# A change to a kernel

A Trainium2 kernel in Tile. Each change is traced through the code before it is run; then its result is given, and at the end why.

## The inputs

From the reference program:

~~~python
kernel_name = 'mk_seq_postln_d1_jaxref_r4_92fd38'
_drawn_inputs = setup_inputs
def setup_inputs(seed: int=0):
    np.random.seed(seed)
    _w = jnp.asarray
    def _L0_attn_setup():
        import jax, jax.numpy as jnp
        import numpy as np
        EMBED_DIM = 256
        PROJ_DIM = 64
        key = jax.random.key(seed)
        kx, kq, kk = jax.random.split(key, 3)
        x = jax.random.normal(kx, (8, 1024, EMBED_DIM), dtype=jnp.float32)
        scale = 1.0 / PROJ_DIM ** 0.5
        q_proj = jax.random.normal(kq, (EMBED_DIM, PROJ_DIM), dtype=jnp.float32) * scale
        k_proj = jax.random.normal(kk, (EMBED_DIM, PROJ_DIM), dtype=jnp.float32) * scale
        return {'x': x, 'q_proj': q_proj, 'k_proj': k_proj}
    _L0_attn_in = _L0_attn_setup()
    def _L0_ffn_setup():
        import jax, jax.numpy as jnp
        import numpy as np
        B, S, D, H, E, F, K = (2, 256, 256, 16, 8, 1024, 2)
        EPS = 1e-05
        def _layernorm(x, g, b):
            mu = jnp.mean(x, axis=-1, keepdims=True)
            var = jnp.mean(jnp.square(x - mu), axis=-1, keepdims=True)
            return (x - mu) * jax.lax.rsqrt(var + EPS) * g + b
        key = jax.random.key(seed)
        ks = jax.random.split(key, 12)
        w = lambda k, shape: jax.random.normal(k, shape, dtype=jnp.float32) * 0.02
        return {'x': jax.random.normal(ks[0], (B, S, D), dtype=jnp.float32), 'ln1_g': jnp.ones((D,), jnp.float32), 'ln1_b': jnp.zeros((D,), jnp.float32), 'ln2_g': jnp.ones((D,), jnp.float32), 'ln2_b': jnp.zeros((D,), jnp.float32), 'Wq': w(ks[1], (D, D)), 'Wk': w(ks[2], (D, D)), 'Wv': w(ks[3], (D, D)), 'Wo': w(ks[4], (D, D)), 'Wg': w(ks[5], (D, E)), 'W1': w(ks[6], (E, D, F)), 'b1': jnp.zeros((E, F), jnp.float32), 'W2': w(ks[7], (E, F, D)), 'b2': jnp.zeros((E, D), jnp.float32)}
    _L0_ffn_in = _L0_ffn_setup()
    _d = {'L0_attn_x': _L0_attn_in['x'], 'L0_attn_q_proj': _L0_attn_in['q_proj'], 'L0_attn_k_proj': _L0_attn_in['k_proj'], 'L0_ffn_ln1_g': _L0_ffn_in['ln1_g'], 'L0_ffn_ln1_b': _L0_ffn_in['ln1_b'], 'L0_ffn_ln2_g': _L0_ffn_in['ln2_g'], 'L0_ffn_ln2_b': _L0_ffn_in['ln2_b'], 'L0_ffn_Wq': _L0_ffn_in['Wq'], 'L0_ffn_Wk': _L0_ffn_in['Wk'], 'L0_ffn_Wv': _L0_ffn_in['Wv'], 'L0_ffn_Wo': _L0_ffn_in['Wo'], 'L0_ffn_Wg': _L0_ffn_in['Wg'], 'L0_ffn_W1': _L0_ffn_in['W1'], 'L0_ffn_b1': _L0_ffn_in['b1'], 'L0_ffn_W2': _L0_ffn_in['W2'], 'L0_ffn_b2': _L0_ffn_in['b2']}
    _x0 = _d['L0_attn_x']
    _d['L0_attn_x'] = jax.random.normal(jax.random.fold_in(jax.random.key(seed), 1), (1, 4096, 256), dtype=_x0.dtype)
    del _x0
    return _d
def setup_inputs(seed=0):
    import zlib
    import numpy as np
    out = dict(_drawn_inputs(seed))
    spreads = {'L0_ffn_ln1_g': (1.0, 0.6),
     'L0_ffn_ln1_b': (0.0, 0.8),
     'L0_ffn_ln2_g': (1.0, 0.6),
     'L0_ffn_ln2_b': (0.0, 0.409),
     'L0_ffn_b1': (0.0, 0.618),
     'L0_ffn_b2': (0.0, 0.1)}
    factors = {'L0_ffn_Wq': 8.0, 'L0_ffn_Wk': 8.0}
    for name, (base, spread) in spreads.items():
        noise = np.random.default_rng([zlib.crc32(name.encode()), seed]).standard_normal(out[name].shape)
        drawn = base * np.exp(spread * noise) if base else spread * noise
        out[name] = jnp.asarray(drawn.astype(out[name].dtype))
    for name, factor in factors.items():
        out[name] = (out[name] * factor).astype(out[name].dtype)
    return out
~~~

## The kernel

This version passes the check below. Parts that the changes do not touch are left out, as marked.

~~~python
from collections import deque
from contextlib import ExitStack
import concourse.bass as bass
import concourse.tile as tile
from concourse import mybir
from concourse.bass import ds
from concourse.masks import make_identity
from concourse._compat import with_exitstack
F32 = mybir.dt.float32
F16 = mybir.dt.float16
I32 = mybir.dt.int32
U32 = mybir.dt.uint32
AF = mybir.ActivationFunctionType
ALU = mybir.AluOpType
AX = mybir.AxisListType
# ... lines 16 to 38 left out
):
    nc = tc.nc
    P = 128
    N, D = x.shape
    NT = N // P
    CH = 512
    NC = N // CH
    TPC = CH // P
    H, DH = 16, 16
    NP = H // 2
    NG = 4
    E = wg.shape[1]
    F = w1.shape[2]
    FT = F // P
    KD = D // P
    LR = q_proj.shape[1]
    EPS = 1e-5
    MS = 32768.0
    VW = DH + 1
    BLK = 256
# ... lines 59 to 65 stand in the diff
    qh_d = dram.tile([2, P, N], F16, name="qh_d")
    ql_d = dram.tile([2, P, N], F16, name="ql_d")
    kh_d = dram.tile([2, P, N], F16, name="kh_d")
    kl_d = dram.tile([2, P, N], F16, name="kl_d")
    x2_d = dram.tile([N, D], F32, name="x2_d")
    list_d = dram.tile([NLIST, 1], I32, name="list_d")
    y_d = dram.tile([2 * N, D], F32, name="y_d")
    w1s_d = dram.tile([E, 2, P, KD, F], F16, name="w1s_d")
    w2s_d = dram.tile([E, 2, P, FT, D], F16, name="w2s_d")
    sc_d = dram.tile([E, P, KD + FT], F32, name="sc_d")
    ident = cp.tile([P, P], F32, name="ident")
    make_identity(nc, ident)
    ident16 = cp.tile([P, P], F16, name="ident16")
    nc.vector.tensor_copy(ident16, ident)
# ... lines 80 to 95 left out
    lnp = cp.tile([P, 4, KD], F32, name="lnp")
    wo_sb = cp.tile([P, KD, D], F32, name="wo_sb")
    wg_sb = cp.tile([P, KD, E], F32, name="wg_sb")
    wts = cp.tile([P, NT, 2], F32, name="wts")
    mainst = ExitStack()
    mp = mainst.enter_context(tc.tile_pool(name="mp", bufs=1))
    xs = cp.tile([P, NT, D], F32, name="xs")
    ks = mp.tile([P, NP, N], F16, name="ks")
    vs = mp.tile([P, NT, H * VW + 16], F32, name="vs")
    qsz = [mp.tile([P, 4, CH], F16, name=f"qsz{i}") for i in range(4)]
# ... lines 106 to 108 left out
    czero = mp.tile([2, CH], F16, name="czero")
    nc.vector.memset(czero, 0.0)
    smp = mainst.enter_context(tc.tile_pool(name="smp", bufs=2))
    ps1st = ExitStack()
    def rstd(dst, var):
# ... lines 114 to 128 stand in the diff
    nc.vector.memset(ckst, 0.0)
    nc.vector.memset(ckst[0:2, :], 1.0)
    nc.vector.memset(ckst[0:1, :], MS)
    qkp = wp.tile([P, KD, 2 * LR], F32, name="qkp")
    wq_sb = wp.tile([P, KD, D], F32, name="wq_sb")
    wk_sb = wp.tile([P, KD, D], F32, name="wk_sb")
    wv_sb = wp.tile([P, KD, D], F32, name="wv_sb")
    for t, src in ((qkp[:, :, :LR], q_proj), (qkp[:, :, LR:], k_proj)):
        nc.sync.dma_start(t, src.rearrange("(c p) n -> p c n", p=P))
    for c in range(NC):
        nc.sync.dma_start(
            xs[:, c * TPC : (c + 1) * TPC, :],
            x[c * CH : (c + 1) * CH, :].rearrange("(j p) d -> p j d", p=P),
        )
    for t, src in ((wq_sb, wq), (wk_sb, wk), (wv_sb, wv), (wo_sb, wo), (wg_sb, wg)):
        nc.sync.dma_start(t, src.rearrange("(c p) n -> p c n", p=P))
    for hd in range(2):
        for p in range(NP):
            nc.sync.dma_start(
                ks[64 * hd + 48 : 64 * hd + 64, p, :].rearrange("r (c n) -> r c n", n=CH),
                ckst.unsqueeze(1).to_broadcast([16, N // CH, CH]),
            )
    for i, t in enumerate((ln1_g, ln1_b, ln2_g, ln2_b)):
        nc.sync.dma_start(lnp[:, i, :], t)
    qkT = wp.tile([P, N], F32, name="qkT")
    kv_sb = wp.tile([LR, D + 1], F32, name="kv_sb")
    nc.vector.memset(kv_sb[:, D : D + 1], 1.0)
# ... lines 156 to 163 stand in the diff
                for j in range(TPC):
                    nc.tensor.transpose(
                        pt[:, j * P : (j + 1) * P], xs[:, c * TPC + j, kt * P : (kt + 1) * P], ident
                    )
                if kt == 0:
                    nc.vector.tensor_copy(xT[:, kt, :], pt)
                else:
                    nc.scalar.copy(xT[:, kt, :], pt)
            pq = a1p.tile([P, CH], F32, name="pq")
            for kt in range(KD):
                nc.tensor.matmul(pq, qkp[:, kt, :], xT[:, kt, :], start=(kt == 0), stop=(kt == KD - 1))
            nc.scalar.activation(qkT[:, c * CH : (c + 1) * CH], pq, AF.Exp)
            pk = a1p.tile([P, TPC, LR], F32, name="pk", bufs=1)
            for j in range(TPC):
                t = c * TPC + j
                nc.tensor.transpose(pk[:, j, :], qkT[LR:, t * P : (t + 1) * P], ident[LR:, LR:])
            kpr = a1.tile([P, TPC, LR], F32, name="kpr")
            nc.vector.tensor_copy(kpr, pk)
            for j in range(TPC):
                nc.tensor.matmul(
                    pkv, kpr[:, j, :], xs[:, c * TPC + j, :],
# ... lines 185 to 213 stand in the diff
    a2pst = ExitStack()
    a2p = a2pst.enter_context(tc.tile_pool(name="a2p", bufs=1, space=PSUM))
    def load_q(G):
        qc, g = divmod(G, NG)
        dst = qsz[G % 4].rearrange("p (a b) n -> p a b n", b=2)
        for hd in range(2):
            for r0, src in ((0, qh_d), (16, ql_d), (32, qh_d)):
                nc.sync.dma_start(
                    dst[64 * hd + r0 : 64 * hd + r0 + 16, :, hd, :],
                    src[hd, 32 * g : 32 * g + 32, qc * CH : (qc + 1) * CH].rearrange(
# ... lines 224 to 226 left out
            nc.sync.dma_start(
                dst[64 * hd + 48 : 64 * hd + 50, :, hd, :],
                czero.unsqueeze(1).to_broadcast([2, 2, CH]),
            )
    mxs = {}
    def s1_tile(G, hq, kc):
        hl, qt = divmod(hq, TPC)
        if G not in mxs:
            mxs[G] = smp.tile([P, 16, 8], F32, name="mx")
        pr = 2 * (G % NG) + hl // 2
        s1 = ps1.tile([P, CH], F32, name="s1")
        nc.tensor.matmul(
            s1, qsz[G % 4][:, hl, qt * P : (qt + 1) * P], ks[:, pr, kc * CH : (kc + 1) * CH],
            start=True, stop=True,
        )
        nc.vector.tensor_reduce(mxs[G][:, hq, kc : kc + 1], s1, AX.X, ALU.max)
    fst = {}
    def front_a(c):
        xc = xs[:, c * TPC : (c + 1) * TPC, :]
        f = fst[c] = {
            "mv": a2.tile([P, 2, TPC, 2], F32, name="mv", bufs=3),
            "rs": a2.tile([P, 2, TPC], F32, name="rs", bufs=3),
            "nb": a2.tile([P, 2, TPC], F32, name="nb", bufs=3),
            "bs": a2.tile([P, 2, TPC, 6], F32, name="bs", bufs=3),
# ... lines 251 to 274 left out
    def norm(f, i, dst, src):
        rs, nb = f["rs"][:, i, :], f["nb"][:, i, :]
        nc.vector.scalar_tensor_tensor(nb, f["mv"][:, i, :, 0], -1.0, rs, ALU.mult, ALU.mult)
# ... lines 278 to 281 left out
    def front_b(c):
        xc = xs[:, c * TPC : (c + 1) * TPC, :]
# ... lines 284 to 292 left out
        f["xh"] = a2.tile([P, TPC, D], F32, name="xh")
        norm(f, 1, f["xh"], xc)
        yield
    def front_t(c):
        xh = fst.pop(c)["xh"]
        hT = a2.tile([P, KD, CH], F32, name="hT")
        hTs[c] = hT
        for kt in range(KD):
# ... lines 301 to 307 left out
    def back(c):
        hT = hTs.pop(c)
        for w, scale, hi_d, lo_d in ((wk_sb, kscale, kh_d, kl_d), (wq_sb, qscale, qh_d, ql_d)):
            for hd in range(2):
# ... lines 312 to 318 left out
                lo = stg.tile([P, CH], F16, name="lo")
# ... lines 320 to 337 left out
        for i in range(2):
            pv = a2p.tile([P, 2, D], F32, name="pp", bufs=3)
# ... lines 340 to 345 left out
            for j in range(2):
                nc.scalar.copy(
# ... lines 348 to 350 left out
            yield
    hTs = {}
    NS1 = NGRP * 32 * 4
    att = ExitStack()
# ... lines 355 to 361 stand in the diff
            nc.vector.tensor_reduce(
                mm.rearrange("p (q b) a -> p a b q", b=2),
                mx.rearrange("p (a b q) k -> p a b q k", a=2, b=2), AX.X, ALU.max,
            )
            pk = smp.tile([P, 2 * TPC, 2, 2], F16, name="pkm")
            res = smp.tile([P, 2 * TPC, 2], F32, name="resm")
            nc.vector.tensor_scalar(pk[:, :, 0, :], mm, -1.0 / MS, None, ALU.mult)
            nc.vector.scalar_tensor_tensor(res, pk[:, :, 0, :], MS, mm, ALU.mult, ALU.add)
            nc.vector.tensor_scalar(pk[:, :, 1, :], res, -1.0, None, ALU.mult)
            yield
            bank = misc()
            pm = bank.bitcast(F16)
# ... lines 374 to 377 left out
            st = smp.tile([8, CH], F16, name="mst")
            nc.scalar.copy(st, pm[:8, :CH])
            msc = dram.tile([8, CH], F16, name="msc", bufs=2)
            nc.sync.dma_start(msc, st)
            dst = qsz[G % 4].rearrange("p (a b) n -> p a b n", b=2)
            for hd in range(2):
                nc.sync.dma_start(
                    dst[64 * hd + 48 : 64 * hd + 50, :, hd, :],
# ... lines 386 to 391 stand in the diff
        chain = deque()
        def run_fill():
# ... lines 394 to 404 stand in the diff
                "B": front_b(i - 1) if 1 <= i <= NC else iter(()),
                "T": front_t(i - 2) if 2 <= i < NC + 2 else iter(()),
                "K": back(i - 2) if 2 <= i < NC + 2 else iter(()),
            }
            s1q = deque((hq, i - 3) for hq in range(16)) if i >= 3 else deque()
            for n, step in enumerate("TABKAKBAKKBKK"):
                next(gen[step], None)
                for _ in range(1 + (n in (0, 5, 9))):
                    if s1q:
# ... lines 414 to 426 stand in the diff
            run_fill()
        pha.close()
        pp = att.enter_context(tc.tile_pool(name="pp", bufs=10))
        cx = att.enter_context(tc.tile_pool(name="cx", bufs=2))
        pts = {}
        ctxs = {}
        def emit_s2(T, j):
            G, kt = divmod(T, 32)
            pr = 2 * (G % NG) + j // 2
            r0 = 64 * (j % 2)
            s2 = ps2.tile([P, CH], F32, name="s2")
            nc.tensor.matmul(
                s2, ks[r0 : r0 + 50, pr, kt * P : (kt + 1) * P], qsz[G % 4][r0 : r0 + 50, j, :],
                start=True, stop=True,
            )
            p = pp.tile([P, CH], F32, name="p")
            nc.scalar.activation(p, s2, AF.Exp)
            pts[T, j] = p
        def emit_av(T):
            if T < 0:
                return
            G, kt = divmod(T, 32)
            bank = banks[G % 2]
            for j in range(4):
                h = 4 * (G % NG) + j
                nc.tensor.matmul(
                    bank[32 * j : 32 * j + 32, :], vs[:, kt, h * VW : h * VW + 32], pts.pop((T, j)),
                    start=(kt == 0), stop=(kt == 31), tile_position=(0, 32 * j),
                )
            if kt == 31:
                avs = cx.tile([P, CH], F32, name="avs", bufs=1)
                nc.scalar.copy(avs, bank)
                chain.append(ctx_gen(G, avs))
                if G % NG == NG - 1:
                    chain.append(chunk_gen(G // NG))
        def ctx_gen(G, avs):
            qc, g = divmod(G, NG)
            yield
            if g == 0:
                ctxs[qc] = cx.tile([P, TPC, D], F32, name="ctxs")
            bank = misc()
            for qt in range(TPC):
                nc.tensor.transpose(bank[:, qt * P : (qt + 1) * P], avs[:, qt * P : (qt + 1) * P], ident)
            pt = bank.rearrange("p (a c) -> p a c", c=32)
            rc = cx.tile([P, 16], F32, name="rc")
            nc.vector.reciprocal(rc, pt[:, :, DH])
            dst = ctxs[qc][:, :, g * 64 : g * 64 + 64].rearrange("p q (h d) -> p q h d", d=DH)
            for qt in range(TPC):
                nc.vector.tensor_tensor(
                    dst[:, qt], pt[:, 4 * qt : 4 * qt + 4, :DH],
# ... lines 477 to 551 stand in the diff
            pr = cx.tile([P, TPC, E], F32, name="pr")
            nc.scalar.activation(pr, lg, AF.Exp)
            yield
            nc.vector.tensor_reduce(s4, pr, AX.X, ALU.add)
            nc.vector.reciprocal(s4, s4)
            nc.vector.tensor_tensor(pr, pr, s4.unsqueeze(2).to_broadcast([P, TPC, E]), ALU.mult)
            m8 = cx.tile([P, TPC, 8], F32, name="m8")
            i8 = cx.tile([P, TPC, 8], U32, name="i8")
            for j in range(TPC):
                nc.vector.max_with_indices(m8[:, j, :], i8[:, j, :], pr[:, j, :])
            yield
            nc.vector.tensor_reduce(s4, m8[:, :, 0:2], AX.X, ALU.add)
            nc.vector.reciprocal(s4, s4)
            nc.vector.tensor_tensor(
                wts[:, qc * TPC : (qc + 1) * TPC, :], m8[:, :, 0:2],
                s4.unsqueeze(2).to_broadcast([P, TPC, 2]), ALU.mult,
# ... lines 568 to 576 left out
            bank = misc()
            Af = A.rearrange("p a e -> p (a e)")
            W = TPC * 2 * E
            nc.tensor.matmul(bank[:, :W], tri, Af, start=True, stop=True)
            nc.tensor.matmul(bank[:, W : 2 * W], ones, Af, start=True, stop=True)
            base = cx.tile([P, TPC * 2, E], F32, name="base")
            tot = bank[:, W : 2 * W].rearrange("p (a e) -> p a e", e=E)
            nc.vector.tensor_copy(base[:, 0, :], off)
            for a in range(1, TPC * 2):
                nc.vector.tensor_tensor(base[:, a, :], base[:, a - 1, :], tot[:, a - 1, :], ALU.add)
            nc.vector.tensor_tensor(off, base[:, TPC * 2 - 1, :], tot[:, TPC * 2 - 1, :], ALU.add)
            nc.vector.tensor_tensor(base, base, bank[:, :W].rearrange("p (a e) -> p a e", e=E), ALU.add)
            nc.vector.tensor_tensor(base, base, A, ALU.mult)
            sl = cx.tile([P, TPC * 2], F32, name="sl")
            nc.vector.tensor_reduce(sl, base, AX.X, ALU.add)
            sli = cx.tile([P, TPC * 2], I32, name="sli")
            nc.vector.tensor_copy(sli, sl)
            yield
            for j in range(TPC):
                for k in range(2):
                    a = 2 * j + k
                    nc.gpsimd.indirect_dma_start(
                        out=list_d, out_offset=bass.IndirectOffsetOnAxis(ap=sli[:, a : a + 1], axis=0),
                        in_=code[:, qc * TPC + j, k : k + 1], in_offset=None,
                    )
                yield
        def split_gen():
            for e in range(E):
                sc = cx.tile([P, KD + FT], F32, name="sc", bufs=1)
                dn = cx.tile([P, KD + FT], F32, name="dn", bufs=1)
                for u in range(4):
# ... lines 608 to 614 stand in the diff
                    else:
                        f0 = 4 * (u - KD)
                        nc.sync.dma_start(
                            wf.rearrange("p (c d) -> p c d", d=D),
# ... lines 619 to 642 stand in the diff
                    for part, t in ((0, hi), (1, lo)):
                        if u < KD:
                            nc.sync.dma_start(w1s_d[e, part, :, u, :], t)
                        else:
                            nc.sync.dma_start(
                                w2s_d[e, part, :, f0 : f0 + 4, :], t.rearrange("p (c d) -> p c d", d=D)
                            )
                    yield
                nc.sync.dma_start(sc_d[e], sc)
                yield
        bg = split_gen()
        padt = cx.tile([P, NLIST // P], I32, name="padt", bufs=1)
        nc.vector.memset(padt, PAD_CODE)
        nc.sync.dma_start(list_d.rearrange("(p n) o -> p (n o)", p=P), padt)
        NSTEP = NGRP * 32
        for T in range(NSTEP + 2):
            cur[0] = T
            emit_av(T - 2)
            def s1():
                nonlocal s1i
                if s1i < NS1:
                    emit_s1(s1i)
                    s1i += 1
                    if s1i % 128 == 0:
                        mgens.append(m_gen(s1i // 128 - 1))
# ... lines 668 to 674 left out
                emit_s2(T, 2)
                emit_s2(T, 3)
            s1()
            run_fill()
            if T >= 32 and T % 2 == 0:
# ... lines 680 to 685 stand in the diff
    att.close()
    ps1st.close()
    mainst.close()
    NDB = NBLK - E
    eb = cp.tile([1, 2, NDB], I32, name="eb")
    with tc.tile_pool(name="pl", bufs=1) as pl:
        cnt = pl.tile([1, E], F32, name="cnt")
        nc.vector.scalar_tensor_tensor(cnt, iota8[0:1, :], -float(N), off[0:1, :], ALU.mult, ALU.add)
        ci = pl.tile([1, E], I32, name="ci")
        nc.vector.tensor_scalar(ci, cnt, float(BLK - 1), None, ALU.add)
        nc.vector.tensor_scalar(ci, ci, BLK.bit_length() - 1, None, ALU.logical_shift_right)
        nb = pl.tile([1, E], F32, name="nb")
        nc.vector.tensor_scalar(nb, ci, 1.0, 1.0, ALU.max, ALU.subtract)
        cum = pl.tile([1, E], F32, name="cum")
        nc.vector.tensor_copy(cum[:, 0:1], nb[:, 0:1])
        for e in range(1, E):
            nc.vector.tensor_tensor(cum[:, e : e + 1], cum[:, e - 1 : e], nb[:, e : e + 1], ALU.add)
        bi_i = pl.tile([1, NDB], I32, name="bi_i")
# ... lines 704 to 712 left out
        nc.vector.tensor_reduce(ef, le, AX.X, ALU.add)
        nc.vector.tensor_tensor(le, le, nb.unsqueeze(1).to_broadcast(sh), ALU.mult)
        ex = pl.tile([1, NDB], F32, name="ex")
        nc.vector.tensor_reduce(ex, le, AX.X, ALU.add)
        nc.vector.tensor_tensor(ex, bi, ex, ALU.subtract)
        nc.vector.tensor_scalar(ex, ex, 1.0, float(BLK), ALU.add, ALU.mult)
        dm = pl.tile([1, NDB], F32, name="dm")
        nc.vector.tensor_scalar(dm, ef, float(E) - 0.5, None, ALU.is_lt)
        nc.vector.tensor_tensor(ex, ex, dm, ALU.mult)
        row = pl.tile([1, NDB], F32, name="row")
        nc.vector.scalar_tensor_tensor(row, ef, float(N), ex, ALU.mult, ALU.add)
        nc.vector.tensor_copy(eb[:, 0, :], row)
        nc.vector.tensor_scalar(ef, ef, float(E - 1), None, ALU.min)
        nc.vector.tensor_copy(eb[:, 1, :], ef)
    with (
        tc.tile_pool(name="mo", bufs=2) as mo,
        tc.tile_pool(name="mop", bufs=2, space=PSUM) as mop,
        tc.manual_schedule(),
    ):
        blk = {}
        def moe_weights(b):
            s = blk[b] = {}
            if b < E:
                s["rows"], es = slice(b * N, b * N + BLK), slice(b, b + 1)
            else:
                i = b - E
                rrow = nc.sync.value_load(eb[0:1, 0, i : i + 1], min_val=0, max_val=E * N)
                re = nc.sync.value_load(eb[0:1, 1, i : i + 1], min_val=0, max_val=E - 1)
                s["rows"], es = ds(rrow, BLK), ds(re, 1)
            s["lt"] = mo.tile([P, 2], I32, name="lt", bufs=5)
            nc.sync.dma_start(s["lt"], list_d[s["rows"], :].rearrange("(p j) o -> p (j o)", j=2))
            s["sc"] = mo.tile([P, KD + FT], F32, name="sct", bufs=4)
            nc.sync.dma_start(s["sc"], sc_d[es].rearrange("o p f -> p (o f)"))
            s["b1"] = mo.tile([P, FT], F32, name="b1t", bufs=4)
            nc.sync.dma_start(s["b1"], b1[es].rearrange("o p f -> p (o f)"))
            s["b2"] = mo.tile([P, D], F32, name="b2t", bufs=4)
            nc.sync.dma_start(s["b2"], b2[es, :].to_broadcast([P, D]))
            for n, src in (("w1", w1s_d), ("w2", w2s_d)):
                s[n] = mo.tile([P, 2, 2048], F16, name=n + "t", bufs=3)
                nc.sync.dma_start(s[n], src[es].rearrange("o h p c f -> p (o h) (c f)"))
        def moe_gather(b):
            s = blk[b]
            gi = mo.tile([P, 2], I32, name="gi", bufs=3)
            nc.vector.tensor_scalar(gi, s["lt"], 1, None, ALU.logical_shift_right)
            nc.vector.tensor_scalar(gi, gi, N - 1, None, ALU.min)
            s["xg"] = mo.tile([P, 2, D], F32, name="xg", bufs=3)
            for j in range(2):
                nc.gpsimd.indirect_dma_start(
                    out=s["xg"][:, j, :], out_offset=None, in_=x2_d,
# ... lines 762 to 764 left out
            for i in range(2):
                nc.vector.tensor_tensor(s["gb"][:, i, :], lnp[:, 2 + i, :], s["sc"][:, :KD], ALU.mult)
        def moe_x(b):
            s = blk[b]
# ... lines 769 to 775 left out
            s["xh"] = mo.tile([P, KD, BLK], F16, name="xhi")
            s["xl"] = mo.tile([P, KD, BLK], F16, name="xlo")
            for kt in range(KD):
                for dst in (s["xh"], xf):
                    nc.scalar.activation(
                        dst[:, kt, :], pt[:, kt, :], AF.Identity,
                        bias=s["gb"][:, 1, kt : kt + 1], scale=s["gb"][:, 0, kt : kt + 1],
# ... lines 783 to 813 left out
        def moe_down(b):
            s = blk.pop(b)
            w = s["w2"].rearrange("p h (c d) -> p h c d", c=FT)
            py = mop.tile([P, 2, D], F32, name="py", bufs=2)
            for j in range(2):
                ops = [(hw, f, m) for f in range(FT) for hw, m in ((0, "hh"), (1, "hh"), (0, "hl"))]
                for n, (hw, f, m) in enumerate(ops):
# ... lines 821 to 824 left out
                    if n % 12 == 11:
                        yield
            yt = mo.tile([P, 2, D], F32, name="yt")
            nc.vector.tensor_tensor(yt, py, s["b2"].unsqueeze(1).to_broadcast([P, 2, D]), ALU.add)
            for j in range(2):
                nc.gpsimd.indirect_dma_start(
                    out=y_d, out_offset=bass.IndirectOffsetOnAxis(ap=s["lt"][:, j : j + 1], axis=0),
                    in_=yt[:, j, :], in_offset=None, bounds_check=2 * N - 1, oob_is_err=False,
                )
            yield
        moe_weights(0)
        moe_weights(1)
        moe_gather(0)
        moe_gather(1)
        moe_x(0)
        for b in range(NBLK + 1):
            if b + 2 < NBLK:
                moe_weights(b + 2)
                moe_gather(b + 2)
            up = moe_up(b) if b < NBLK else iter(())
            down = moe_down(b - 1) if b >= 1 else iter(())
            for n in range(5):
                next(up, None)
                if n == 1 and b + 1 < NBLK:
                    moe_x(b + 1)
                next(down, None)
    with tc.tile_pool(name="fin", bufs=3) as fin:
        for c in range(NC):
            yy = fin.tile([P, TPC, 2, D], F32, name="yy")
            nc.sync.dma_start(
                yy, y_d[2 * c * CH : 2 * (c + 1) * CH, :].rearrange("(j p k) d -> p j k d", p=P, k=2)
            )
            bs = fin.tile([P, TPC, 6], F32, name="bs3")
            mv = fin.tile([P, TPC, 2], F32, name="mv3")
            rs = fin.tile([P, TPC], F32, name="rs3")
            for j in range(TPC):
                t = c * TPC + j
                xt = xs[:, t, :]
                for k in range(2):
                    nc.vector.scalar_tensor_tensor(
                        xt, yy[:, j, k, :], wts[:, t, k : k + 1], xt, ALU.mult, ALU.add
                    )
                nc.vector.bn_stats(bs[:, j, :], xt)
                nc.vector.bn_aggr(mv[:, j, :], bs[:, j, :])
            rstd(rs, mv[:, :, 1])
            o = fin.tile([P, TPC, D], F32, name="o")
            for j in range(TPC):
                nc.vector.tensor_scalar(
                    o[:, j, :], xs[:, c * TPC + j, :], mv[:, j, 0:1], rs[:, j : j + 1], ALU.subtract, ALU.mult
                )
            nc.scalar.dma_start(out[c * CH : (c + 1) * CH, :].rearrange("(j p) d -> p j d", p=P), o)
_OUT_SHAPE = (4096, 256)
def _layouts(inputs):
    import numpy as _np
    a = {k: _np.asarray(v) for k, v in inputs.items()}
    def cols(v):
        return v.reshape(2, 128).T
    def heads(w):
# ... lines 883 to 903 left out
def kernel(**inputs):
# ... lines 905 to 910 left out
    for name, a in _layouts(inputs).items():
        arrays[f"in_{name}_dram"] = a
        args.append(
            nc.dram_tensor(f"in_{name}_dram", a.shape, _mybir.dt.from_np(a.dtype), kind="ExternalInput").ap()
        )
    args.append(nc.dram_tensor("out_0_dram", _OUT_SHAPE, F32, kind="ExternalOutput").ap())
# ... lines 917 to 920 left out
~~~

## The check

Each version is built for the chip and then run in the instruction-level simulator with its race detector on. The run must end, and the outputs must be finite and agree with the reference within bounds. A version can fail by a data race, a semaphore race, a deadlock, NaN or inf, wrong values, a read of memory that it has not written, or a refusal by the build. The simulator fills memory that was never written with NaN and refuses most reads of bytes that still belong to an earlier tile. Tile gives a tile its slot at its first write; tiles of one tag take their slots in the order in which the code first writes them, while other ready work may be reordered; a deadlock over slots is found when the kernel is built.

## Change 1, to the kernel above

~~~diff
--- before.py
+++ after.py
@@ -59,7 +59,7 @@
     NBLK = 2 * N // BLK + E - 1
     NLIST = E * N + BLK
     PAD_CODE = 4 * N - 1
-    LEAD = 7
+    LEAD = 8
     NGRP = NC * NG
     dram = ctx.enter_context(tc.tile_pool(name="dram", bufs=1, space=DRAM))
     cp = ctx.enter_context(tc.tile_pool(name="cp", bufs=1))
@@ -114,15 +114,12 @@
         n = var.shape[1]
         nc.vector.tensor_scalar(dst, var, EPS, None, ALU.add)
         nc.gpsimd.tensor_tensor(dst, dst, mhalf[:, :n], ALU.pow)
-    def half_exponent(pool, v, up, down):
-        n = v.shape[1]
-        ei = pool.tile([P, n], I32, name="ei", bufs=1)
-        nc.vector.tensor_scalar(ei, v.bitcast(I32), 23, None, ALU.logical_shift_right)
-        nc.vector.tensor_scalar(ei, ei, 127, None, ALU.add)
-        nc.vector.tensor_scalar(ei, ei, 1, None, ALU.logical_shift_right)
-        nc.vector.tensor_scalar(up.bitcast(I32), ei, 23, None, ALU.logical_shift_left)
-        nc.vector.tensor_scalar(ei, ei, -1, 254, ALU.mult, ALU.add)
-        nc.vector.tensor_scalar(down.bitcast(I32), ei, 23, None, ALU.logical_shift_left)
+    def half_exponent(v, up, down):
+        nc.vector.tensor_scalar(
+            up.bitcast(I32), v.bitcast(I32), 1, 0x3F800000, ALU.logical_shift_right, ALU.bitwise_and
+        )
+        nc.vector.tensor_scalar(up.bitcast(I32), up.bitcast(I32), 64 << 23, None, ALU.add)
+        nc.vector.tensor_scalar(down.bitcast(I32), up.bitcast(I32), -1, 254 << 23, ALU.mult, ALU.add)
     pha = ExitStack()
     wp = pha.enter_context(tc.tile_pool(name="wp", bufs=1))
     ckst = wp.tile([16, CH], F16, name="ckst")
@@ -156,8 +153,34 @@
     qscale = wp.tile([P, 2], F32, name="qscale")
     kscale = wp.tile([P, 2], F32, name="kscale")
     with tc.tile_pool(name="a1", bufs=2) as a1, tc.tile_pool(name="a1p", bufs=2, space=PSUM) as a1p:
+        def balance():
+            bnd = a1.tile([P, KD], F32, name="bnd", bufs=1)
+            bnd2 = a1.tile([P, KD], F32, name="bnd2", bufs=1)
+            nc.vector.scalar_tensor_tensor(bnd, lnp[:, 0, :], -1.0, lnp[:, 0, :], ALU.mult, ALU.max)
+            nc.vector.scalar_tensor_tensor(bnd2, lnp[:, 1, :], -1.0, lnp[:, 1, :], ALU.mult, ALU.max)
+            nc.vector.scalar_tensor_tensor(bnd, bnd, 16.0, bnd2, ALU.mult, ALU.add)
+            pb = a1p.tile([P, 4], F32, name="pb", bufs=1)
+            for i, w in enumerate((wq_sb, wk_sb)):
+                aw = a1.tile([P, KD, D], F32, name="aw", bufs=1)
+                nc.vector.scalar_tensor_tensor(aw, w, -1.0, w, ALU.mult, ALU.max)
+                for hd in range(2):
+                    for kt in range(KD):
+                        nc.tensor.matmul(
+                            pb[:, 2 * i + hd : 2 * i + hd + 1],
+                            aw[:, kt, hd * P : (hd + 1) * P], bnd[:, kt : kt + 1],
+                            start=(kt == 0), stop=(kt == KD - 1),
+                        )
+            bb = a1.tile([P, 4], F32, name="bb", bufs=1)
+            nc.vector.tensor_scalar(bb, pb, 1e-18, 1e18, ALU.max, ALU.min)
+            ratio = a1.tile([P, 2], F32, name="ratio", bufs=1)
+            nc.vector.reciprocal(ratio, bb[:, 0:2])
+            nc.vector.tensor_tensor(ratio, ratio, bb[:, 2:4], ALU.mult)
+            half_exponent(ratio, qscale, kscale)
+            nc.vector.tensor_scalar(qscale, qscale, 0.25, None, ALU.mult)
         pkv = a1p.tile([LR, D], F32, name="pkv", bufs=1)
         for c in range(NC):
+            if c == NC - 2:
+                balance()
             xT = a1.tile([P, KD, CH], F32, name="xT")
             for kt in range(KD):
                 pt = a1p.tile([P, CH], F32, name="pt")
@@ -185,29 +208,6 @@
                     start=(c == 0 and j == 0), stop=(c == NC - 1 and j == TPC - 1),
                 )
         nc.vector.tensor_copy(kv_sb[:, :D], pkv)
-        bnd = a1.tile([P, KD], F32, name="bnd", bufs=1)
-        bnd2 = a1.tile([P, KD], F32, name="bnd2", bufs=1)
-        nc.vector.scalar_tensor_tensor(bnd, lnp[:, 0, :], -1.0, lnp[:, 0, :], ALU.mult, ALU.max)
-        nc.vector.scalar_tensor_tensor(bnd2, lnp[:, 1, :], -1.0, lnp[:, 1, :], ALU.mult, ALU.max)
-        nc.vector.scalar_tensor_tensor(bnd, bnd, 16.0, bnd2, ALU.mult, ALU.add)
-        pb = a1p.tile([P, 4], F32, name="pb", bufs=1)
-        for i, w in enumerate((wq_sb, wk_sb)):
-            aw = a1.tile([P, KD, D], F32, name="aw", bufs=1)
-            nc.vector.scalar_tensor_tensor(aw, w, -1.0, w, ALU.mult, ALU.max)
-            for hd in range(2):
-                for kt in range(KD):
-                    nc.tensor.matmul(
-                        pb[:, 2 * i + hd : 2 * i + hd + 1],
-                        aw[:, kt, hd * P : (hd + 1) * P], bnd[:, kt : kt + 1],
-                        start=(kt == 0), stop=(kt == KD - 1),
-                    )
-        bb = a1.tile([P, 4], F32, name="bb", bufs=1)
-        nc.vector.tensor_scalar(bb, pb, 1e-18, 1e18, ALU.max, ALU.min)
-        ratio = a1.tile([P, 2], F32, name="ratio", bufs=1)
-        nc.vector.reciprocal(ratio, bb[:, 0:2])
-        nc.vector.tensor_tensor(ratio, ratio, bb[:, 2:4], ALU.mult)
-        half_exponent(a1, ratio, qscale, kscale)
-        nc.vector.tensor_scalar(qscale, qscale, 0.25, None, ALU.mult)
     stg = pha.enter_context(tc.tile_pool(name="stg", bufs=2))
     a2 = pha.enter_context(tc.tile_pool(name="a2", bufs=2))
     ps1 = ps1st.enter_context(tc.tile_pool(name="ps1", bufs=3, space=PSUM))
@@ -355,7 +355,8 @@
     with tc.manual_schedule():
         def emit_s1(i):
             G, r = divmod(i, 128)
-            s1_tile(G, *divmod(r, 8))
+            kc, hq = divmod(r, 16)
+            s1_tile(G, hq, kc)
         def m_gen(G):
             mx = mxs.pop(G)
             mm = smp.tile([P, 2 * TPC, 2], F32, name="mm")
@@ -386,6 +387,7 @@
                     msc[4 * hd : 4 * hd + 4, :].rearrange("(r a) n -> r a n", r=2),
                 )
         cur = [0]
+        pace = [3]
         def misc():
             return banks[((cur[0] - 2) // 32 + 1) % 2]
         mgens = []
@@ -394,11 +396,12 @@
             for g in list(mgens):
                 if next(g, 1):
                     mgens.remove(g)
-            while chain:
+            while chain and cur[0] % pace[0] == 0:
                 if next(chain[0], 1):
                     chain.popleft()
                     continue
                 break
+        s1i = 128
         for i in range(NC + 3):
             gen = {
                 "A": front_a(i) if i < NC else iter(()),
@@ -414,13 +417,16 @@
                         s1_tile(0, *s1q.popleft())
             while s1q:
                 s1_tile(0, *s1q.popleft())
+            if 5 <= i < NC + 2:
+                for _ in range(4):
+                    emit_s1(s1i)
+                    s1i += 1
         a2pst.close()
         psb = att.enter_context(tc.tile_pool(name="psb", bufs=1, space=PSUM))
         banks = [psb.tile([P, CH], F32, name=f"bank{i}") for i in range(2)]
         ps2 = att.enter_context(tc.tile_pool(name="ps2", bufs=3, space=PSUM))
-        s1i = 128
         mgens.append(m_gen(0))
-        for _ in range(LEAD):
+        while s1i < 128 + 4 * LEAD:
             for _ in range(4):
                 emit_s1(s1i)
                 s1i += 1
@@ -477,75 +483,87 @@
                     rc[:, 4 * qt : 4 * qt + 4].unsqueeze(2).to_broadcast([P, 4, DH]), ALU.mult,
                 )
             yield
+        def half_gen(qc, half, ctxt, lg, misc, tags=("ctxT", "x2", "xh2", "mT")):
+            t0 = qc * TPC + 2 * half
+            bank = misc()
+            for j in range(2):
+                for kt in range(KD):
+                    nc.tensor.transpose(
+                        bank[:, (2 * kt + j) * P : (2 * kt + j + 1) * P],
+                        ctxt[:, 2 * half + j, kt * P : (kt + 1) * P], ident,
+                    )
+            ctxT = cx.tile([P, KD, 2 * P], F32, name="ctxT", tag=tags[0], bufs=1)
+            nc.scalar.copy(ctxT.rearrange("p k n -> p (k n)"), bank)
+            yield
+            bank = misc()
+            po = bank.rearrange("p (j d) -> p j d", j=2)
+            for j in range(2):
+                for kt in range(KD):
+                    nc.tensor.matmul(
+                        po[:, j, :], ctxT[:, kt, j * P : (j + 1) * P], wo_sb[:, kt, :],
+                        start=(kt == 0), stop=(kt == KD - 1),
+                    )
+            x2 = cx.tile([P, 2, D], F32, name="x2", tag=tags[1], bufs=1)
+            nc.vector.tensor_tensor(x2, po, xs[:, t0 : t0 + 2, :], ALU.add)
+            nc.gpsimd.tensor_tensor(xs[:, t0 : t0 + 2, :], xs[:, t0 : t0 + 2, :], x2, ALU.add)
+            yield
+            bs = cx.tile([P, 2, 6], F32, name="bs2")
+            mv = cx.tile([P, 2, 2], F32, name="mv2")
+            rs = cx.tile([P, 2], F32, name="rs2")
+            for j in range(2):
+                nc.vector.bn_stats(bs[:, j, :], x2[:, j, :])
+                nc.vector.bn_aggr(mv[:, j, :], bs[:, j, :])
+            rstd(rs, mv[:, :, 1])
+            yield
+            xh = cx.tile([P, 2, D], F32, name="xh2", tag=tags[2], bufs=1)
+            for j in range(2):
+                nc.vector.tensor_scalar(
+                    xh[:, j, :], x2[:, j, :], mv[:, j, 0:1], rs[:, j : j + 1], ALU.subtract, ALU.mult
+                )
+            nc.sync.dma_start(
+                x2_d[t0 * P : (t0 + 2) * P, :].rearrange("(j p) d -> p j d", p=P), xh
+            )
+            yield
+            bank = misc()
+            for j in range(2):
+                for kt in range(KD):
+                    nc.tensor.transpose(
+                        bank[:, (2 * kt + j) * P : (2 * kt + j + 1) * P],
+                        xh[:, j, kt * P : (kt + 1) * P], ident,
+                    )
+            mT = cx.tile([P, KD, 2 * P], F32, name="mT", tag=tags[3], bufs=1)
+            for kt in range(KD):
+                nc.scalar.activation(
+                    mT[:, kt, :], bank[:, 2 * kt * P : 2 * (kt + 1) * P], AF.Identity,
+                    bias=lnp[:, 3, kt : kt + 1], scale=lnp[:, 2, kt : kt + 1],
+                )
+            yield
+            bank = misc()
+            for j in range(2):
+                for kt in range(KD):
+                    nc.tensor.matmul(
+                        bank[:, j * E : (j + 1) * E], mT[:, kt, j * P : (j + 1) * P], wg_sb[:, kt, :],
+                        start=(kt == 0), stop=(kt == KD - 1),
+                    )
+            nc.vector.tensor_copy(
+                lg[:, 2 * half : 2 * half + 2, :], bank[:, : 2 * E].rearrange("p (j e) -> p j e", e=E)
+            )
+            yield
         def chunk_gen(qc):
             ctxt = ctxs.pop(qc)
             lg = cx.tile([P, TPC, E], F32, name="lg")
-            for half in range(2):
-                t0 = qc * TPC + 2 * half
-                bank = misc()
-                for j in range(2):
-                    for kt in range(KD):
-                        nc.tensor.transpose(
-                            bank[:, (2 * kt + j) * P : (2 * kt + j + 1) * P],
-                            ctxt[:, 2 * half + j, kt * P : (kt + 1) * P], ident,
-                        )
-                ctxT = cx.tile([P, KD, 2 * P], F32, name="ctxT", bufs=1)
-                nc.scalar.copy(ctxT.rearrange("p k n -> p (k n)"), bank)
-                yield
-                bank = misc()
-                po = bank.rearrange("p (j d) -> p j d", j=2)
-                for j in range(2):
-                    for kt in range(KD):
-                        nc.tensor.matmul(
-                            po[:, j, :], ctxT[:, kt, j * P : (j + 1) * P], wo_sb[:, kt, :],
-                            start=(kt == 0), stop=(kt == KD - 1),
-                        )
-                x2 = cx.tile([P, 2, D], F32, name="x2", bufs=1)
-                nc.vector.tensor_tensor(x2, po, xs[:, t0 : t0 + 2, :], ALU.add)
-                nc.gpsimd.tensor_tensor(xs[:, t0 : t0 + 2, :], xs[:, t0 : t0 + 2, :], x2, ALU.add)
-                yield
-                bs = cx.tile([P, 2, 6], F32, name="bs2")
-                mv = cx.tile([P, 2, 2], F32, name="mv2")
-                rs = cx.tile([P, 2], F32, name="rs2")
-                for j in range(2):
-                    nc.vector.bn_stats(bs[:, j, :], x2[:, j, :])
-                    nc.vector.bn_aggr(mv[:, j, :], bs[:, j, :])
-                rstd(rs, mv[:, :, 1])
-                yield
-                xh = cx.tile([P, 2, D], F32, name="xh2", bufs=1)
-                for j in range(2):
-                    nc.vector.tensor_scalar(
-                        xh[:, j, :], x2[:, j, :], mv[:, j, 0:1], rs[:, j : j + 1], ALU.subtract, ALU.mult
-                    )
-                nc.sync.dma_start(
-                    x2_d[t0 * P : (t0 + 2) * P, :].rearrange("(j p) d -> p j d", p=P), xh
-                )
-                yield
-                bank = misc()
-                for j in range(2):
-                    for kt in range(KD):
-                        nc.tensor.transpose(
-                            bank[:, (2 * kt + j) * P : (2 * kt + j + 1) * P],
-                            xh[:, j, kt * P : (kt + 1) * P], ident,
-                        )
-                mT = cx.tile([P, KD, 2 * P], F32, name="mT", bufs=1)
-                for kt in range(KD):
-                    nc.scalar.activation(
-                        mT[:, kt, :], bank[:, 2 * kt * P : 2 * (kt + 1) * P], AF.Identity,
-                        bias=lnp[:, 3, kt : kt + 1], scale=lnp[:, 2, kt : kt + 1],
-                    )
-                yield
-                bank = misc()
-                for j in range(2):
-                    for kt in range(KD):
-                        nc.tensor.matmul(
-                            bank[:, j * E : (j + 1) * E], mT[:, kt, j * P : (j + 1) * P], wg_sb[:, kt, :],
-                            start=(kt == 0), stop=(kt == KD - 1),
-                        )
-                nc.vector.tensor_copy(
-                    lg[:, 2 * half : 2 * half + 2, :], bank[:, : 2 * E].rearrange("p (j e) -> p j e", e=E)
-                )
-                yield
+            if qc < NC - 1:
+                yield from half_gen(qc, 0, ctxt, lg, misc)
+                yield from half_gen(qc, 1, ctxt, lg, misc)
+            else:
+                other = ("whi", "wlo", "wf", "avs")
+                pair = [
+                    half_gen(qc, 0, ctxt, lg, lambda: banks[0]),
+                    half_gen(qc, 1, ctxt, lg, lambda: banks[1], other),
+                ]
+                while pair:
+                    pair = [g for g in pair if not next(g, 1)]
+                    yield
             s4 = cx.tile([P, TPC], F32, name="s4")
             nc.vector.tensor_reduce(s4, lg, AX.X, ALU.max)
             nc.vector.tensor_tensor(lg, lg, s4.unsqueeze(2).to_broadcast([P, TPC, E]), ALU.subtract)
@@ -608,7 +626,7 @@
                     wf = cx.tile([P, F], F32, name="wf", bufs=1)
                     hi = cx.tile([P, F], F16, name="whi", bufs=1)
                     lo = cx.tile([P, F], F16, name="wlo", bufs=1)
-                    mx2 = cx.tile([P, 4], F32, name="mx2", bufs=1)
+                    sm = cx.tile([P, 4], F32, name="sm", bufs=1)
                     if u < KD:
                         nc.sync.dma_start(wf, w1[e, u * P : (u + 1) * P, :])
                         c0, nsc = u, 1
@@ -619,24 +637,20 @@
                             w2[e, f0 * P : (f0 + 4) * P, :].rearrange("(c p) d -> p c d", p=P),
                         )
                         c0, nsc = KD + f0, 4
+                    W = F // nsc
                     yield
-                    wq4 = wf.rearrange("p (c d) -> p c d", d=D)
-                    for i in range(2):
-                        nc.vector.tensor_reduce(
-                            mx2[:, 2 * i : 2 * i + 2], wq4[:, 2 * i : 2 * i + 2, :], AX.X, ALU.max,
-                            apply_absolute_value=True,
-                        )
+                    yield
+                    for i in range(nsc):
+                        cs = slice(i * W, (i + 1) * W)
+                        nc.scalar.activation(lo[:, cs], wf[:, cs], AF.Abs, accum_out=sm[:, i : i + 1])
                         yield
-                    if nsc == 1:
-                        nc.vector.tensor_reduce(mx2[:, 0:1], mx2, AX.X, ALU.max)
-                    mv = mx2[:, :nsc]
-                    nc.vector.tensor_scalar(mv, mv, 1e-30, None, ALU.max)
-                    half_exponent(cx, mv, sc[:, c0 : c0 + nsc], dn[:, c0 : c0 + nsc])
+                    half_exponent(sm[:, :nsc], sc[:, c0 : c0 + nsc], dn[:, c0 : c0 + nsc])
                     yield
                     for i in range(4):
                         k = c0 + (i if nsc == 4 else 0)
                         cs = slice(i * D, (i + 1) * D)
                         nc.scalar.activation(hi[:, cs], wf[:, cs], AF.Copy, scale=dn[:, k : k + 1])
+                        yield
                         nc.scalar.activation(wf[:, cs], wf[:, cs], AF.Copy, scale=dn[:, k : k + 1])
                         nc.gpsimd.tensor_tensor(lo[:, cs], wf[:, cs], hi[:, cs], ALU.subtract)
                         yield
@@ -680,6 +694,7 @@
                 next(bg, None)
             if T % 32 == 8 and T // 32 + 2 < NGRP:
                 load_q(T // 32 + 2)
+        pace[0] = 1
         while chain:
             cur[0] += 1
             run_fill()
~~~

### Trace

1. The diff, hunk by hunk.
 - `LEAD` 7 to 8: 32 early s1 tiles instead of 28.
 - `half_exponent`: three VectorE ops, no `ei` tile.
 - `balance()`: the `bnd/aw/pb/bb/ratio` block moves from after the loop to c == 6, in pools a1 and a1p.
 - `emit_s1`: kc becomes the outer index, hq the inner.
 - `pace = [3]`: `run_fill` advances `chain` only when `cur[0] % 3 == 0`.
 - `s1i = 128` moves ahead of the front loop, which now emits 4 tiles per pass for i = 5..9. A `while` tops up to 160.
 - `chunk_gen` is split into `half_gen`. The last chunk runs both halves side by side, on banks[0] and banks[1], with tags whi, wlo, wf and avs for the second.
 - `split_gen`: `mx2` gives way to `sm`, filled by Abs with `accum_out`; more yields.
 - `pace[0] = 1` after the main loop.

2. `half_exponent`. With exponent field e, `(v >> 1) & 0x3F800000` leaves (e >> 1) << 23. Adding 64 << 23 gives ((e >> 1) + 64) << 23, and `down` is 254 minus that field. Does fp32 arithmetic spoil these? The ALU is exact only below 2^24 in general, but every value is k·2^23 with k below 256, so all are representable. The mask itself is 127·2^23. `up` and `down` stay reciprocal powers of two.

3. `balance()` at c = 6. PSUM in a1p: pt 2, pq 2, pkv 1, pk 1, pb 1, which is 7 banks, the same set as before. `pkv` is mid-accumulation, and a first matmul clears bits only in its own bank, by the Trainium skill's PSUM page; `pb` sits in another bank. `lnp`, `wq_sb` and `wk_sb` are written by DMAs traced before the loop. `qscale` is still made before `back`. Closed.

4. Early s1. For i = 5..9, s1i runs 128..147, so G = 1 with kc 0 for r = 0..15 and kc 1 for r = 16..19. Chunk kc is already used by `s1q` at i = kc + 3, so kc 0 is ready at 5 and kc 1 at 4. The top-up to 160 stays at kc 1. The `load_q(1)` call is in left-out lines; nothing is concluded from it.

5. `split_gen`. Yields per u: for u < 2, 2 + 1 + 1 + 8 + 1 = 13; for u ≥ 2, 2 + 4 + 1 + 8 + 1 = 16. Per expert that is 58 + 1 = 59, and for eight 472. `next(bg, None)` runs at even T from 32 to 1024, 497 times, so it ends at T = 976. The last chunk is queued at T = 1025, hence the borrowed whi, wlo and wf tags are free by then. Sizes: whi 2048 B against ctxT 2048, wlo 2048 against x2, wf 4096 against 2048, avs 2048 against mT.
 `sm` columns 0..nsc-1 are written by `accum_out` before `half_exponent` reads them. A row sum near 16 gives dn = 2^-2, so fp16 `hi` stays normal for typical weights.

6. `pace`. Does the slower chain still empty in time for the single-buffered `avs`? The line is `avs = cx.tile([P, CH], F32, name="avs", bufs=1)`, written in `emit_av` when kt == 31. `emit_av(T - 2)` reaches that for group G at T = 32G + 33. The reader is the transpose step in `ctx_gen(G, avs)`, run from `chain`.

7. Steps per generator. A yield returns None, so `run_fill` breaks after one step; an exhausted generator is popped and the next is entered in the same call. `ctx_gen` has 2 yields, and its transposes come in the second step. `chunk_gen` before the last has: 6 in each `half_gen` (ctxT, x2, statistics, xh, mT, lg), 12 together; one after `pr` Exp; one after `max_with_indices`; one after `sli`; four in the scatter loop. That is at least 19. Left-out lines there could only add yields.

8. First chunk by hand. At T = 129 (group 3), `ctx_gen(3)` and `chunk_gen(0)` are appended. 129 is a multiple of 3.
 - T = 129: ctx_gen(3) first yield. T = 132: its transposes.
 - T = 135: it ends, and chunk step 1 runs. Step n runs at 135 + 3(n − 1), so step 19 at T = 189.
 - T = 161: group 4 writes `avs`, and `ctx_gen(4)` is appended behind the chunk.
 - T = 192 at the earliest: the chunk ends; ctx_gen(4) takes only its first yield.
 - T = 193: `emit_av(191)` has G = 5, kt = 31: the next `avs` is written.
 - T = 195 at the earliest: ctx_gen(4) finally transposes group 4's `avs`.
 The new tile's first write is therefore placed before the old tile's last reads. With one advance per T the chunk would have ended well inside 32 steps.

9. Might the machine still run it in another order? The copy `nc.scalar.copy(avs, bank)` for group 5 reads banks[1] and needs the only avs slot, which is freed by the transposes of T = 195 or later. Those write `misc()`, at cur 195: (193 // 32 + 1) % 2 = (6 + 1) % 2 = 1, and the same through cur 225: banks[1] again. They must wait until group 5's copy has read that bank. Copy waits for transposes, and transposes wait for copy: a cycle on the data itself. The queues make it worse: exps of T = 193 stand behind the copy on ScalarE's FIFO, and the fourth s2 matmul of that T needs one of three ps2 slots that those exps free.

10. Could a left-out `run_fill` in lines 668 to 674 double the rate? Four s1 tiles per T are needed; one `s1()` is printed, and three more with two `if` lines and `emit_s2(T, 0)`, `emit_s2(T, 1)` would account for all seven. Another phase as a check: group 7 ends at T = 257; steps start at 258, the chunk starts at 264 and ends at 321 at the earliest, and ctx_gen(8) transposes at 324 or later, while `avs` of group 9 is written at 321. It misses there too.

11. Forecast. The arithmetic, PSUM and tag-sharing changes hold up. The pace of 3 makes a 19-step chunk outlast the life of a one-slot `avs`, giving a circular wait already in the first chunk, independent of timing. The build should find a deadlock over slots before any value is computed.

Verdict before the run: it deadlocks (chance of passing: 6 in 100).

### Result

The version deadlocked.

~~~text
DeadlockException: Deadlock detected!
Tile avs_8690 (needed by I-8691, InstTensorCopy from kernel.py::464) is waiting for a slot of tag 'avs' (without tag= or offset=, a tile's tag is its name) of pool 'cx' (bufs=1); all of that tag's slots are held by avs_7528.
Tile s2_8713 (needed by I-8714, InstMatmult from kernel.py::444) is waiting for a slot of tag 's2' (without tag= or offset=, a tile's tag is its name) of pool 'ps2' (bufs=3); all of that tag's slots are held by s2_8695, s2_8699, s2_8709.
If the tiles on a line above must be live at the same time, raise bufs= for their tag or give some of them another tag.
  line 932, in kernel: with _tile.TileContext(nc) as tc:
~~~

## Trying a fix

Steps 8 and 9 found it: group 5's `avs_8690` (I-8691) waits on group 4's `avs_7528`, whose transposes come later. `s2_8713` (I-8714) is step 9's queue effect: all three `ps2` slots are held. The chain must reach those transposes before T = 193; pace 2 keeps one slot.

~~~diff
--- before.py
+++ after.py
@@ -388,5 +388,5 @@
                 )
         cur = [0]
-        pace = [3]
+        pace = [2]
         def misc():
             return banks[((cur[0] - 2) // 32 + 1) % 2]
~~~

With 19 chunk steps, `ctx_gen(3)` starts at T = 130, the chunk at 134, its last step is at 170, and `ctx_gen(4)` transposes at 174, before 193. Eight chunks repeat this phase every 128 T, and nine further hidden yields would still fit. No memory is added. The remaining risk is a fault the deadlock hid, likely in the left-out placement of `load_q(1)`, the borrowed tags of the last chunk, or the new weight scales. Chance of passing: 85 in 100.

The patched version passed the check.

The pass confirms that advancing at even T keeps the one-slot `avs`; the patched version was not run on a chip. The patch cures the fault for the check and gives up part of the slower pace. "Eight chunks repeat this phase every 128 T" is false: seven do; the last is queued at T = 1025 and runs after the loop with `pace[0] = 1`. Group numbers were computed, not in the message. Where `load_q(1)` stands was guessed at.

## Why change 1 failed

One slot lasts until its tile's last reader, so that reader must be able to run before the next tile's first write. Here it must also be placed before that write, because a reader placed later waits for it, by the data and the queues of step 9. The rule comes from the check's terms and the message; the code shows the reader queued in `chain` behind `chunk_gen`.

The kernel printed first had the same one-slot `avs`, but `while chain:` advanced at every T, so the first chunk, counted at the printed 19 steps, took its last one at T = 149, before group 4 ended at 161.

On a chip. The build stops while the instructions are being ordered, so no program exists and nothing reaches a chip.

The trace in hindsight. The forecast before the first run was right. Steps 6 to 9 decided it, with the chunk counted at the printed 19 steps. The message confirms both parts, the `avs` slot and the `s2` slots.

One slip, without effect: step 4's "kc 0 is ready at 5"; its own rule, i = kc + 3, gives 3.

Step 10 weighed a second `run_fill` in left-out lines; the result fits the printed single call. Step 7 allowed for left-out lines that could only lengthen the chunk. The build stopped before any value from steps 2 to 5 could show. The patched version keeps those parts of the change and passed, so they hold together in this check, though no run tested each alone.

To carry over. When a change slows the rate at which a queue of deferred steps advances, recount for each tile whose reader waits in that queue, behind the longest generator, whether the reader can still run before the write that takes over the tile's slot. A reader placed after that write can do so only if neither its data nor its engine's queue makes it wait for that write.
